# A change to a kernel

A Trainium2 kernel in Tile. Each change is traced through the code before it is run; then its result is given, and at the end why.

## The inputs

The reference program's inputs, by name, type and shape:

~~~text
x: float32 [4, 256, 256]
ctx_768: float32 [4, 4096, 192]
mask_BxS2_bf1: bool [4, 4096]
mask_BxS_bf1: bool [4, 256]
L0_xattn_Wq: float32 [256, 256]
L0_xattn_Wk: float32 [192, 256]
L0_xattn_Wv: float32 [192, 256]
L0_xattn_Wo: float32 [256, 256]
L0_attn_Wq: float32 [256, 512]
L0_attn_Wk: float32 [256, 512]
L0_attn_Wv: float32 [256, 512]
L0_attn_Wo: float32 [512, 256]
L0_ffn_gate_W: float32 [8, 256]
L0_ffn_gate_b: float32 [8]
L0_ffn_wi_W: float32 [1024, 256]
L0_ffn_wi_b: float32 [1024]
L0_ffn_wo_W: float32 [256, 1024]
L0_ffn_wo_b: float32 [256]
L0_ffn_lora_A: float32 [8, 4, 256]
L0_ffn_lora_B: float32 [8, 1024, 4]
L1_xattn_Wq: float32 [256, 128]
L1_xattn_Wk: float32 [192, 128]
L1_xattn_Wv: float32 [192, 256]
L1_xattn_W_film_in: float32 [256, 512]
L1_xattn_b_film_in: float32 [512]
L1_xattn_W_film_out: float32 [256, 512]
L1_xattn_b_film_out: float32 [512]
L1_xattn_g_norm_in: float32 [256]
L1_xattn_b_norm_in: float32 [256]
L1_xattn_g_norm_out: float32 [256]
L1_xattn_b_norm_out: float32 [256]
L1_xattn_g_ffn: float32 [256]
L1_xattn_b_ffn: float32 [256]
L1_xattn_W1: float32 [256, 1024]
L1_xattn_b1: float32 [1024]
L1_xattn_W2: float32 [1024, 256]
L1_xattn_b2: float32 [256]
L1_xattn_log_dt: float32 [256]
L1_xattn_A_re: float32 [256, 64]
L1_xattn_A_im: float32 [256, 64]
L1_xattn_C_re: float32 [256, 64]
L1_xattn_C_im: float32 [256, 64]
L1_xattn_D_skip: float32 [256]
L1_xattn_mod_gate: float32 []
L1_attn_Wq: float32 [256, 256]
L1_attn_bq: float32 [256]
L1_attn_Wk: float32 [256, 256]
L1_attn_bk: float32 [256]
L1_attn_Wv: float32 [256, 256]
L1_attn_bv: float32 [256]
L1_attn_Wp: float32 [256, 256]
L1_attn_bp: float32 [256]
L1_ffn_weight: float32 [256, 256]
L1_ffn_bias: float32 [256]
L1_ffn_delta_w: float32 [256, 8]
L1_ffn_delta_act: float32 [1]
~~~

## The kernel

This version passes the check below. Parts that the changes do not touch are left out, as marked.

~~~python
import math
from contextlib import ExitStack
from functools import partial
import numpy as np
import concourse.bass as bass
import concourse.tile as tile
from concourse import mybir
from concourse.masks import make_identity
F32 = mybir.dt.float32
BF16 = mybir.dt.bfloat16
I32 = mybir.dt.int32
U32 = mybir.dt.uint32
U8 = mybir.dt.uint8
AF = mybir.ActivationFunctionType
ALU = mybir.AluOpType
AX = mybir.AxisListType
PSUM = bass.MemoryType.PSUM
P = 128
B, S, D = 4, 256, 256
NB = B * 2
G, DC = 4096, 192
GT = G // P
# ... lines 23 to 66 left out
def layernorm(c, pool, out, src, n=NB):
# ... lines 68 to 78 left out
def to_channels(c, psum, out, src, n=NB, gain=None, bias=None):
    nc = c.nc
    for k in range(2):
        for i0 in range(0, n, 4):
            m = min(4, n - i0)
            ps = psum.tile([P, 512], F32, tag="mm", name="ps_t")
            for i in range(m):
                nc.tensor.transpose(ps[:, i * P : (i + 1) * P], src[:, i0 + i, k * P : (k + 1) * P], c.ident)
            dst = out[:, k, i0 * P : (i0 + m) * P]
            if gain is not None:
                nc.vector.tensor_scalar(dst, ps[:, : m * P], gain[:, k : k + 1], bias[:, k : k + 1], ALU.mult, ALU.add)
# ... lines 90 to 93 left out
def normed_channels(c, pool, psum):
    xnT = pool.tile([P, 2, B * S], F32, tag="xnT", name="xnT")
    with c.tc.tile_pool(name="norm", bufs=1) as tmp:
        xn = tmp.tile([P, NB, D], F32, tag="xn", name="xn")
# ... lines 98 to 109 left out
def add_projected(c, psum, b, ons, wo, bias=None):
    nc = c.nc
    n = len(ons)
    for tt in range(2):
# ... lines 114 to 120 left out
        if bias is not None:
            nc.gpsimd.tensor_tensor(xi, xi, bias, ALU.add)
def l0_xattn_weights(c, pool):
    w = Ctx()
    w.wk = load_kk(c, pool, "x0_wk", c.nc.scalar)
    w.mu = pool.tile([64, S], U8, tag="mu", name="mu")
# ... lines 127 to 131 left out
def mask_rows(c, pool, mu):
    nc = c.nc
    mf = pool.tile([64, S], F32, tag="mf", name="mf")
    nc.vector.tensor_scalar(mf, mu, 1.0, BIG, ALU.subtract, ALU.mult)
# ... lines 136 to 139 left out
def context_keys(c, pool, b, c4, queue=None):
    t = pool.tile([P, 1536], F32, tag="ctxT", name="ctxT")
    (queue or c.nc.sync).dma_start(t, c.a["ctxT"][b, c4])
    return t
def load_kk(c, pool, name, queue=None):
# ... lines 145 to 148 left out
    for i in range(2):
        queue.dma_start(t[64 * i : 64 * i + 64, 1, :], c.a[name][P:DC, :])
    return t
def l0_xattn(c, w):
# ... lines 153 to 155 left out
    with ExitStack() as es:
        one = es.enter_context(tc.tile_pool(name="x0_one", bufs=1))
        ring = es.enter_context(tc.tile_pool(name="x0_ring", bufs=7, space=PSUM))
        acc = es.enter_context(tc.tile_pool(name="x0_acc", bufs=1, space=PSUM))
        two = es.enter_context(tc.tile_pool(name="x0_two", bufs=2))
# ... lines 161 to 163 left out
        for i in range(2):
            kt = one.tile([P, 2, G], F32, tag=f"kt{i}", name=f"kt{i}")
            kts.append(kt)
            v = one.tile([P, GT * 8 * W + 16], F32, tag=f"v{i}", name=f"v{i}")
            vs.append(v)
            m = one.tile([P, 2, P], F32, tag=f"mexp{i}", name=f"mexp{i}")
            mexps.append(m)
# ... lines 171 to 175 left out
        def keys(b, gp):
            gs = slice(gp * P, (gp + 1) * P)
            for c4 in range(4):
                ctxT = context_keys(c, two, b, c4, nc.scalar if (b, gp) == (0, 0) else nc.sync)
                pss = [bank("ps_k0"), bank("ps_k1")]
                for j, ps in enumerate(pss):
                    nc.tensor.matmul(ps, w.wk[:, 0, gs], ctxT[:, j * 512 : (j + 1) * 512], start=True, stop=False)
                for j, ps in enumerate(pss):
                    hs = slice(64 * j, 64 * j + 64)
                    nc.tensor.matmul(ps, w.wk[hs, 1, gs], ctxT[hs, 1024:1536], start=False, stop=True)
                ks = two.tile([P, 2, 512], F32, tag="ks", name="ks")
                for j, ps in enumerate(pss):
                    nc.scalar.copy(ks[:, j, :], ps)
                for i in range(2):
                    for h in range(4):
                        r = 64 * i + 16 * h
                        nc.sync.dma_start(
                            kts[gp][32 * h : 32 * h + 16, i, c4 * 1024 : (c4 + 1) * 1024],
                            ks[r : r + 16].rearrange("p j n -> p (j n)"),
                        )
                yield
        def values(b, gp):
            v = vs[gp]
            gs = slice(gp * P, (gp + 1) * P)
            for c4 in range(4):
                ctxT = context_keys(c, two, b, c4)
                pss = [bank("ps_v0"), bank("ps_v1")]
                for i in range(4):
                    ks = slice(i * P, (i + 1) * P)
                    for j, ps in enumerate(pss):
                        k0 = j * 512 + i * P
                        nc.tensor.matmul(ps[:, ks], ctxT[:, k0 : k0 + P], w.wv[:, 0, gs], start=True, stop=False)
                    for j, ps in enumerate(pss):
# ... lines 209 to 216 left out
                for j, ps in enumerate(pss):
                    n0 = (8 * c4 + 4 * j) * 8
                    o = v[:, n0 * W : (n0 + 32) * W].rearrange("p (n d) -> p n d", d=W)
                    nc.scalar.copy(o[:, :, 0:16], ps.rearrange("p (n d) -> p n d", d=16))
                yield
# ... lines 222 to 224 left out
        for v, m in zip(vs, mexps):
# ... lines 226 to 231 left out
        def queries(u):
            b, g = divmod(u, 4)
            ps = bank("ps_q")
            for k in range(2):
                nc.tensor.matmul(
                    ps[:, :S],
                    w.wq[:, k, g * P : (g + 1) * P],
                    xnT[:, k, b * S : (b + 1) * S],
                    start=(k == 0),
                    stop=(k == 1),
                )
            q = two.tile([P, S], F32, tag="qa", name="qa")
            nc.vector.tensor_scalar(q, ps[:, :S], 0.25, c.cols[:, 3:4], ALU.mult, ALU.add)
            qas[u] = q
            mxs[u] = two.tile([P, 2, 4, 8], F32, tag="mx", name="mx")
        def with_largest(u):
            mexp = mexps[u % 2]
            nc.vector.tensor_reduce(
                mexp.rearrange("p t (h r) -> p t h r", r=32)[:, :, :, 16], mxs.pop(u), AX.X, ALU.max, negate=True
# ... lines 251 to 255 left out
            nc.vector.tensor_tensor(qb, ps[:, :S], qas.pop(u), ALU.add)
            qbs[u] = qb
        o_pss, late = {}, []
        def sums(k):
            if not late:
                return
            u, n, ew = late.pop(0)
# ... lines 263 to 277 left out
        def finish(u):
            b, g = divmod(u, 4)
            on = one.tile([P, S], F32, tag=f"on{g}", name=f"on{g}")
            attn_finish(c, two, ring, o_pss.pop(u)[:, :S], on)
            ons.append(on)
# ... lines 283 to 285 left out
        def step(s, a):
            ew = {}
            for hp in range(2):
# ... lines 289 to 320 left out
                if s:
                    weigh(1)
                    for h, ps in ts.items():
                        e = two.tile([P, 2, S], F32, tag=f"e{h}", name=f"e{h}")
                        nc.scalar.activation(e, ps.rearrange("p (k n) -> p k n", k=2), AF.Exp)
                        ew[h] = e
                if a:
                    for h, ps in ta.items():
                        nc.vector.tensor_reduce(mxs[u][:, tt, h, ch : ch + 1], ps, AX.X, ALU.max)
                sums(hp)
            if s:
                late.extend((s[0], 2 * s[1] + k, ew) for k in range(2))
        n = 16 * 16
        projections = {}
        for u in range(14):
            nb, ngp = divmod(u // 2 + 1, 2)
            projections[u] = (keys, values)[u % 2](nb, ngp), nb, ngp
        first_keys, first_values = keys(0, 0), values(0, 0)
        queries(0)
        for t in range(-LEAD, n):
            if t < 0:
                i = t + LEAD
                if i < 16 and i % 4 == 0:
                    next(first_keys, None)
                if i % 4 == 2 or i == 17:
                    next(first_values, None)
            u, kp = divmod(t, 16)
            ua, ka = divmod(t + LEAD, 16)
            if ua < 16 and ka == 0 and ua > 0:
                queries(ua)
# ... lines 351 to 353 left out
            if u in projections:
# ... lines 355 to 357 left out
                if kp % 3 == 0:
                    next(steps, None)
        for _ in range(2):
            sums(0)
def ctx_channels(c, psum, out, cx):
    nc = c.nc
    ps = psum.tile([P, 512], F32, tag="mm", name="ps_c0")
    for i in range(4):
        nc.tensor.transpose(ps[:, i * P : (i + 1) * P], cx[:, i, 0:P], c.ident)
    nc.vector.tensor_copy(out[:, 0, :], ps)
    ps = psum.tile([P, 512], F32, tag="mm", name="ps_c1")
    for i in range(4):
        nc.tensor.transpose(ps[0:64, i * P : (i + 1) * P], cx[:, i, P:DC], c.ident)
# ... lines 371 to 379 left out
def l0_attn(c, w, beside):
    nc, tc = c.nc, c.tc
    with ExitStack() as es:
        big = es.enter_context(tc.tile_pool(name="a0_big", bufs=3, space=PSUM))
        psum = es.enter_context(tc.tile_pool(name="a0_ps", bufs=2, space=PSUM))
        two = es.enter_context(tc.tile_pool(name="a0_two", bufs=2))
        def bank(name):
            return psum.tile([P, 512], F32, tag="mm", name=name)
        def tokens(b):
            xn = two.tile([P, 2, D], F32, tag="xn", name="xn")
            layernorm(c, two, xn, c.x[:, 2 * b : 2 * b + 2, :], n=2)
            xnT = two.tile([P, 2, S], F32, tag="xnT", name="xnT")
            ps = bank("ps_t")
            for k in range(2):
                for i in range(2):
                    nc.tensor.transpose(
                        ps[:, k * S + i * P : k * S + (i + 1) * P], xn[:, i, k * P : (k + 1) * P], c.ident
                    )
            nc.vector.tensor_copy(xnT.rearrange("p k n -> p (k n)"), ps)
            vn = two.tile([P, 2, 512], F32, tag="vn", name="vn")
            for tt in range(2):
                ps = bank("ps_v")
                for k in range(2):
                    nc.tensor.matmul(
                        ps, xnT[:, k, tt * P : (tt + 1) * P], w.wv[:, k, :], start=(k == 0), stop=(k == 1)
                    )
                nc.scalar.copy(vn[:, tt, :], ps)
            return xnT, vn
        def queries_keys(xnT, g):
            ps = bank("ps_qk")
            for i, wt in enumerate((w.wq, w.wk)):
# ... lines 411 to 428 left out
        def masked_scores(lhs, rhs, which, name):
            s = two.tile([P, 4, S + P], F32, tag=name, name=name)
            pss = [big.tile([P, 2, 512], F32, tag="big", name="ps_s") for _ in range(2)]
# ... lines 432 to 442 left out
            for j, ps in enumerate(pss):
                nc.vector.tensor_tensor(s[:, 2 * j : 2 * j + 2, :], ps[:, :, 0 : S + P], m, ALU.mult)
            return s
        def summed(terms, name, scale=None):
            ps = bank("ps_" + name)
            n = len(terms)
            for tt in range(2):
                for j, (values, scores) in enumerate(terms):
                    for h in range(4):
                        hs = slice(32 * h, 32 * h + 32)
                        nc.tensor.matmul(
                            ps[hs, tt * P : S],
                            values[:, tt, hs],
                            scores[:, h, tt * S : S + tt * P],
# ... lines 457 to 465 left out
        def first_half(u):
            b, g = divmod(u, 4)
            if g == 0:
                rows[b] = tokens(b)
# ... lines 470 to 482 left out
        late = first_half(0)
        oTs = []
        for u in range(16):
            nxt = first_half(u + 1) if u + 1 < 16 else None
            for _ in range(2):
                next(beside, None)
            oTs.append(second_half(u, *late))
            late = nxt
# ... lines 491 to 493 left out
        for _ in beside:
            pass
# ... lines 496 to 506 left out
def l0_ffn(c, w):
    nc, tc = c.nc, c.tc
    with ExitStack() as es:
        one = es.enter_context(tc.tile_pool(name="f0_one", bufs=1))
        psum = es.enter_context(tc.tile_pool(name="f0_ps", bufs=4, space=PSUM))
        xnT = normed_channels(c, one, psum)
        two = es.enter_context(tc.tile_pool(name="f0_two", bufs=2))
        ps = psum.tile([P, NB, 40], F32, tag="mm", name="ps_g")
        for i in range(NB):
# ... lines 516 to 519 left out
        logits = one.tile([P, NB, 8], F32, tag="logits", name="logits")
        nc.vector.tensor_tensor(logits, ps[:, :, 0:8], w.bg.unsqueeze(1).to_broadcast([P, NB, 8]), ALU.add)
        low = one.tile([P, NB, 32], F32, tag="low", name="low")
        nc.scalar.copy(low, ps[:, :, 8:40])
        top = one.tile([P, NB, 8], F32, tag="top", name="top")
        idx = one.tile([P, NB, 8], U32, tag="idx", name="idx")
        for i in range(NB):
            nc.vector.max(top[:, i, :], logits[:, i, :])
            nc.vector.max_index(idx[:, i, :], top[:, i, :], logits[:, i, :])
        first = one.tile([P, NB], F32, tag="first", name="first")
        nc.vector.tensor_copy(first, idx[:, :, 0])
        hot = one.tile([P, NB, 8], F32, tag="hot", name="hot")
        nc.vector.tensor_tensor(
            hot,
            w.iota.unsqueeze(1).to_broadcast([P, NB, 8]),
            first.unsqueeze(2).to_broadcast([P, NB, 8]),
            ALU.is_equal,
        )
        kept = one.tile([P, NB, 32], F32, tag="kept", name="kept")
        nc.vector.tensor_tensor(
            kept.rearrange("p n (e r) -> p (n e) r", r=4),
            low.rearrange("p n (e r) -> p (n e) r", r=4),
            hot.rearrange("p n e -> p (n e)").unsqueeze(2).to_broadcast([P, NB * 8, 4]),
            ALU.mult,
        )
        keptT = one.tile([32, B * S], F32, tag="keptT", name="keptT")
        for half in range(2):
            ps = psum.tile([P, 512], F32, tag="mm", name="ps_kt")
            for i in range(4):
                nc.tensor.transpose(ps[0:32, i * P : (i + 1) * P], kept[:, half * 4 + i, :], c.ident)
            nc.scalar.copy(keptT[:, half * 512 : (half + 1) * 512], ps[0:32, :])
        for half in range(2):
            ts = slice(half * 512, (half + 1) * 512)
            hT = two.tile([P, 8, 512], F32, tag="hT", name="hT")
            for j in range(8):
# ... lines 555 to 559 left out
                nc.scalar.activation(hT[:, j, :], ps, AF.Relu, bias=w.bi[:, j : j + 1])
            for i in range(4):
# ... lines 562 to 566 left out
                xi = c.x[:, half * 4 + i, :]
# ... lines 568 to 573 left out
def nearest(nc, out, x, scale):
    nc.vector.tensor_scalar(out, x, scale, MAGIC, ALU.mult, ALU.add)
    nc.vector.tensor_scalar(out, out, MAGIC, None, ALU.subtract)
def exp_less(c, pool, x, less, shape, tag):
    nc = c.nc
    t = {n: pool.tile(shape, F32, tag=f"{tag}_{n}", name=f"{tag}_{n}") for n in ("x", "k", "r", "p", "o")}
# ... lines 580 to 590 left out
def cmul(v, out, a, b, tmp):
# ... lines 592 to 594 left out
    v.tensor_tensor(o0, o0, tmp, ALU.subtract)
# ... lines 596 to 598 left out
def s4d_kernel(c, pool, psum):
# ... lines 600 to 609 left out
    for half in range(2):
        nc.sync.dma_start(ldt[64 * half : 64 * half + 64, :], c.a["s4_ldt"][half].partition_broadcast(64))
# ... lines 612 to 617 left out
    yield
# ... lines 619 to 630 left out
    yield
# ... lines 632 to 652 left out
    yield
# ... lines 654 to 662 left out
    for lev in range(8):
# ... lines 664 to 676 left out
        yield
    sums = new("sums", [P, 2, 16, 16])
    for g0 in range(0, 16, 4):
        pss = [psum.tile([P, 512], F32, tag="mm", name="ps_sn") for _ in range(2)]
        for g in range(4):
            for i in range(2):
                for half, ps in enumerate(pss):
                    hs = slice(64 * half, 64 * half + 64)
# ... lines 685 to 691 left out
        for half, ps in enumerate(pss):
            t = new("kept", [P, 4, P])
            v.tensor_tensor(t, ps.rearrange("p (g n) -> p g n", g=4), own.unsqueeze(1).to_broadcast([P, 4, P]), ALU.mult)
            v.tensor_reduce(
                sums[:, half, g0 : g0 + 4, :].rearrange("p g a -> p (g a)"),
                t.rearrange("p g (a e) -> p (g a) e", e=8),
                AX.X,
                ALU.add,
            )
        yield
    out = new("out", [32, 8, S])
    for a0 in range(0, 16, 4):
        ps = psum.tile([P, 512], F32, tag="mm", name="ps_st")
        for a in range(4):
            nc.tensor.transpose(
                ps[0:32, a * P : (a + 1) * P], sums.rearrange("p h g a -> p (h g) a")[:, :, a0 + a], c.ident
# ... lines 708 to 712 left out
        yield
    v.tensor_tensor(out[:, :, 0], out[:, :, 0], skip, ALU.add)
    for half in range(2):
        nc.sync.dma_start(
            c.kern[:, half, :].rearrange("(g e) l -> g e l", e=8), out[16 * half : 16 * half + 16, :, :]
        )
def l1_context_keys(c, es):
    nc, tc = c.nc, c.tc
    w = Ctx()
    one = es.enter_context(tc.tile_pool(name="x1_kt", bufs=1))
    two = es.enter_context(tc.tile_pool(name="x1_ks", bufs=2))
    w.psum = es.enter_context(tc.tile_pool(name="x1_ps", bufs=1, space=PSUM))
    w.wk = load_kk(c, one, "x1_wku")
    w.wq = load_k(c, one, "x1_wq4")
    w.keep = load(c, one, "x1_keep", [P, NB], dt=U8)
    w.kts = [one.tile([P, 4, G // 4], F32, tag=f"kt{i}", name=f"kt{i}") for i in range(2)]
    w.mask = one.tile([P, G // 4], BF16, tag="mask", name="mask")
    nc.vector.memset(w.mask, 0.0)
    w.pick = one.tile([P, B, P], BF16, tag="pick", name="pick")
    for b in range(B):
        nc.sync.dma_start(w.mask[b:P:32, :], c.mrowb[b].rearrange("(j k) -> j k", j=4))
        nc.vector.tensor_copy(w.pick[:, b, :], c.cols[:, 5 + b : 6 + b].to_broadcast([P, P]))
    def keys(b):
        kt = w.kts[b % 2]
        for c4 in range(4):
            ctxT = context_keys(c, two, b, c4)
            for j in range(2):
                hs = slice(64 * j, 64 * j + 64)
                ps = w.psum.tile([P, 512], F32, tag="mm", name="ps_k")
                nc.tensor.matmul(ps, w.wk[:, 0, :], ctxT[:, j * 512 : (j + 1) * 512], start=True, stop=False)
                nc.tensor.matmul(ps, w.wk[hs, 1, :], ctxT[hs, 1024:1536], start=False, stop=True)
                ks = two.tile([P, 512], F32, tag="ks", name="ks")
                nc.scalar.copy(ks, ps)
                for h in range(4):
                    nc.sync.dma_start(
                        kt[32 * c4 : 32 * c4 + 32, h, j * 512 : (j + 1) * 512], ks[32 * h : 32 * h + 32, :]
                    )
                yield
    w.keys = keys
    return w
def l1_context(c, w):
    nc, tc = c.nc, c.tc
    units = [(b, tt, h) for b in range(B) for tt in range(2) for h in range(4)]
    psum = w.psum
    with ExitStack() as es:
        one = es.enter_context(tc.tile_pool(name="x1_one", bufs=1))
        acc = es.enter_context(tc.tile_pool(name="x1_acc", bufs=1, space=PSUM))
        pst = es.enter_context(tc.tile_pool(name="x1_pt", bufs=2, space=PSUM))
# ... lines 761 to 771 stand in the diff
            nc.sync.dma_start(c.xt[:, 2 * b : 2 * b + 2, :], xt)
            xT = one.tile([P, 2, S], F32, tag="xT", name="xT")
            ps = psum.tile([P, 512], F32, tag="mm", name="ps_t")
            for k in range(2):
                for i in range(2):
                    nc.tensor.transpose(
                        ps[:, k * S + i * P : k * S + (i + 1) * P], xt[:, i, k * P : (k + 1) * P], c.ident
                    )
            nc.vector.tensor_copy(xT.rearrange("p k n -> p (k n)"), ps)
            return xT
        def queries(xT):
            q = one.tile([P, 4, S], F32, tag="q", name="q")
            for h in range(0, 4, 2):
                ps = psum.tile([P, 2, S], F32, tag="mm", name="ps_q")
                for j in range(2):
                    for k in range(2):
                        nc.tensor.matmul(
                            ps[:, j, :],
                            w.wq[:, k, (h + j) * P : (h + j + 1) * P],
                            xT[:, k, :],
                            start=(k == 0),
                            stop=(k == 1),
                        )
                nc.vector.tensor_scalar(q[:, h : h + 2, :], ps, 32.0 ** -0.5, None, ALU.mult)
            return q
        qs, cxs = {}, {}
# ... lines 798 to 812 stand in the diff
                for j in range(4):
                    rs = slice(32 * j, 32 * j + 32)
                    nc.tensor.matmul(pss[j // 2][:, j % 2, :], w.pick[rs, b, :], w.mask[rs, cs], start=True, stop=False)
                for j in range(4):
                    rs = slice(32 * j, 32 * j + 32)
                    nc.tensor.matmul(
                        pss[j // 2][:, j % 2, :],
                        qs[b][rs, h, tt * P : (tt + 1) * P],
                        kt[rs, h, cs],
                        start=False,
                        stop=True,
                    )
# ... lines 825 to 870 stand in the diff
                        for h, (e, diag) in enumerate(es):
                            nc.tensor.matmul(
                                ps[:, i * P : (i + 1) * P],
                                e[c4][:, half, i * P : (i + 1) * P],
                                diag,
                                start=(h == 0),
                                stop=(h == 3),
# ... lines 878 to 915 stand in the diff
                if tt == 0 and b > 0:
# ... lines 917 to 933 stand in the diff
    with c.tc.If(flag > 0):
        l1_context_general(c)
def l1_context_general(c):
    nc, tc = c.nc, c.tc
    w = Ctx()
    with ExitStack() as es:
        one = es.enter_context(tc.tile_pool(name="x1_one", bufs=1))
        big = es.enter_context(tc.tile_pool(name="x1_big", bufs=2, space=PSUM))
        psum = es.enter_context(tc.tile_pool(name="x1_ps", bufs=2, space=PSUM))
        acc = es.enter_context(tc.tile_pool(name="x1_acc", bufs=2, space=PSUM))
        w.wq = load_k(c, one, "x1_wq")
        w.wk = load_k192(c, one, "x1_wk")
        w.keep = load(c, one, "x1_keep", [P, NB], dt=U8)
        out = one.tile([P, NB, DC], F32, tag="cn", name="cn")
        xT = one.tile([P, 2, B * S], F32, tag="xT", name="xT")
        with tc.tile_pool(name="xg_xt", bufs=1) as tmp:
            xt = tmp.tile([P, NB, D], F32, tag="xt", name="xt")
            nc.sync.dma_start(xt, c.xt)
            to_channels(c, psum, xT, xt)
        two = es.enter_context(tc.tile_pool(name="x1_two", bufs=2))
        keep = one.tile([P, NB], F32, tag="keep", name="keep")
        nc.vector.tensor_copy(keep, w.keep)
        qzs = []
        for i in range(2):
            q = one.tile([P, 4, S], F32, tag=f"qz{i}", name=f"qz{i}")
            nc.gpsimd.memset(q, 0.0)
            for h in range(4):
                r = 64 * (h % 2) + 32
                nc.gpsimd.memset(q[r : r + 1, h, :], 1.0)
            qzs.append(q)
        def load_ctx(b):
            cx = two.tile([P, GT, DC], F32, tag="cx", name="cx")
            for ch in range(8):
                nc.sync.dma_start(
                    cx[:, ch * 4 : (ch + 1) * 4, :],
                    c.a["ctx"][b, ch * 512 : (ch + 1) * 512, :].rearrange("(n p) c -> p n c", p=P),
                )
            return cx
        def keys_queries(b, cx):
            kts = [one.tile([P, G], F32, tag=f"kt{g}", name=f"kt{g}") for g in range(2)]
            for ch in range(8):
                cs = slice(ch * 512, (ch + 1) * 512)
                mu = two.tile([P, 512], U8, tag="mu", name="mu")
                nc.sync.dma_start(mu, c.a["gmask"][b, cs].partition_broadcast(P))
                mb = two.tile([P, 512], F32, tag="mb", name="mb")
                nc.vector.tensor_scalar(mb, mu, 1.0, c.cols[:, 4:5], ALU.subtract, ALU.mult)
                ctxT = two.tile([P, 2, 512], F32, tag="ctxT", name="ctxT")
                ctx_channels(c, psum, ctxT, cx[:, ch * 4 : (ch + 1) * 4, :])
# ... lines 982 to 987 left out
            for g in range(2):
                ps = psum.tile([P, 512], F32, tag="mm", name="ps_q")
                for k in range(2):
                    nc.tensor.matmul(
                        ps[:, :S],
                        w.wq[:, k, g * P : (g + 1) * P],
                        xT[:, k, b * S : (b + 1) * S],
# ... lines 995 to 1001 left out
        units = [(b, tt, h) for b in range(B) for tt in range(2) for h in range(4)]
        cxs, kts = {0: load_ctx(0)}, {}
        def scores(u):
            b, tt, h = units[u]
            if (tt, h) == (0, 0):
                kts[b] = keys_queries(b, cxs[b])
            if (tt, h) == (0, 1) and b + 1 < B:
                cxs[b + 1] = load_ctx(b + 1)
            sc = two.tile([P, G], F32, tag="sc", name="sc")
            for c2 in range(4):
                ps = big.tile([P, 2, 512], F32, tag="big", name="ps_s")
                for j in range(2):
                    ch = 2 * c2 + j
                    nc.tensor.matmul(
                        ps[:, j, :],
                        qzs[b % 2][:, h, tt * P : (tt + 1) * P],
                        kts[b][h // 2][:, ch * 512 : (ch + 1) * 512],
                        start=True,
                        stop=True,
                    )
                nc.scalar.copy(sc[:, c2 * 1024 : (c2 + 1) * 1024], ps)
            return sc
        def chosen(u, sc):
            b, tt, h = units[u]
            top = two.tile([P, 32], F32, tag="top", name="top")
            wk = two.tile([P, G], F32, tag="wk", name="wk")
            neg = two.tile([P, 1], F32, tag="neg", name="neg")
            src = sc
            for r in range(4):
                t8 = top[:, 8 * r : 8 * r + 8]
                nc.vector.max(t8, src)
                if r == 0:
                    nc.vector.tensor_scalar(neg, top[:, 0:1], -1.0, None, ALU.mult)
                nc.vector.match_replace(wk, t8, src, TAKEN)
                src = wk
            nc.scalar.activation(sc, sc, AF.Exp, bias=neg)
            e32 = two.tile([P, 32], F32, tag="e32", name="e32")
            nc.scalar.activation(e32, top, AF.Exp, bias=neg)
            nc.vector.scalar_tensor_tensor(wk, wk, TAKEN, sc, ALU.is_equal, ALU.mult)
            r = two.tile([P, 1], F32, tag="r", name="r")
            nc.vector.tensor_reduce(r, e32, AX.X, ALU.add)
            nc.vector.reciprocal(r, r)
            nc.vector.tensor_scalar(r, r, 0.25, keep[:, 2 * b + tt : 2 * b + tt + 1], ALU.mult, ALU.mult)
            return wk, r
        def gathered(u, wk, r):
            b, tt, h = units[u]
            ps_c = acc.tile([P, 512], F32, tag="acc", name="ps_c")
            for n0 in range(0, GT, 4):
# ... lines 1050 to 1052 left out
                wT = two.tile([P, 512], F32, tag="wT", name="wT")
                nc.scalar.copy(wT, ps)
                for i in range(4):
                    nc.tensor.matmul(
                        ps_c[:, :DC],
                        wT[:, i * P : (i + 1) * P],
                        cxs[b][:, n0 + i, :],
# ... lines 1060 to 1063 left out
            if h == 0:
                nc.vector.tensor_scalar(o, ps_c[:, :DC], r, None, ALU.mult)
            else:
                nc.vector.scalar_tensor_tensor(o, ps_c[:, :DC], r, o, ALU.mult, ALU.add)
        sc = scores(0)
        late = None
        for u in range(len(units)):
            nxt = scores(u + 1) if u + 1 < len(units) else None
            got = chosen(u, sc)
            if late:
                late()
            late = partial(gathered, u, *got)
            sc = nxt
        late()
        nc.sync.dma_start(c.cn, out)
# ... lines 1079 to 1094 left out
def l1_ssm(c, w):
    nc, tc = c.nc, c.tc
    with ExitStack() as es:
        one = es.enter_context(tc.tile_pool(name="s1_one", bufs=1))
        two = es.enter_context(tc.tile_pool(name="s1_two", bufs=2))
        psum = es.enter_context(tc.tile_pool(name="s1_ps", bufs=8, space=PSUM))
        xt = one.tile([P, NB, D], F32, tag="xt", name="xt")
        nc.sync.dma_start(xt, c.xt)
        cn = one.tile([P, NB, DC], F32, tag="cn", name="cn")
        nc.sync.dma_start(cn, c.cn)
        kern = one.tile([P, 2, S], F32, tag="kern", name="kern")
        nc.sync.dma_start(kern, c.kern)
        cnT = one.tile([P, 2, B * S], F32, tag="cnT", name="cnT")
        for i0 in range(0, NB, 4):
            ctx_channels(c, psum, cnT[:, :, i0 * P : (i0 + 4) * P], cn[:, i0 : i0 + 4, :])
        vT = one.tile([P, 2, B * S], F32, tag="vT", name="vT")
        for k in range(2):
            ks = slice(k * P, (k + 1) * P)
            for half in range(2):
                ts = slice(half * 512, (half + 1) * 512)
# ... lines 1115 to 1130 left out
        xi = one.tile([P, NB, D], F32, tag="xi", name="xi")
        layernorm(c, one, xi, xt)
        for i in range(NB):
# ... lines 1134 to 1154 left out
        yh = one.tile([P, 2, 2, B, D], F32, tag="yh", name="yh")
        for f in range(2):
            for b in range(0, B, 2):
                pss = []
                for s in range(2):
# ... lines 1160 to 1165 left out
                    pss.append(ps)
                kc, ks = (kh[:, f, s, :].unsqueeze(1).to_broadcast([P, 2, D]) for s in range(2))
                for s, (k0, k1, op) in enumerate(((kc, ks, ALU.subtract), (ks, kc, ALU.add))):
# ... lines 1169 to 1173 left out
        for b in range(0, B, 2):
# ... lines 1175 to 1193 left out
        to_channels(c, psum, hT, xi, gain=w.gf, bias=w.bf)
        for half in range(2):
            ts = slice(half * 512, (half + 1) * 512)
            gT = two.tile([P, 8, 512], F32, tag="gT", name="gT")
            for j in range(8):
# ... lines 1199 to 1203 left out
                nc.scalar.activation(gT[:, j, :], ps, AF.Gelu, bias=w.b1[:, j : j + 1])
            for n in range(4):
                i = half * 4 + n
# ... lines 1207 to 1214 left out
        for i in range(NB):
# ... lines 1216 to 1219 left out
def l1_attn_weights(c, pool):
# ... lines 1221 to 1231 left out
    for i in range(3):
        if i < 2:
# ... lines 1234 to 1236 left out
            w.qk.append(t)
            t = pool.tile([P, 2, P], F32, tag=f"a1_mexp{i}", name=f"a1_mexp{i}")
            nc.gpsimd.memset(t, 0.0)
            w.mexp.append(t)
        t = pool.tile([P, 2, 16, 32], F32, tag=f"a1_v{i}", name=f"a1_v{i}")
        nc.gpsimd.memset(t[:, :, :, 16:32], 1.0)
        w.v.append(t)
    return w
def newton_rsqrt(c, pool, var, n):
# ... lines 1246 to 1252 left out
    for _ in range(3):
# ... lines 1254 to 1257 left out
def row_norm(c, pool, name, b):
# ... lines 1259 to 1266 left out
    for i in range(2):
        v.tensor_scalar(
            xn[:, i, :], c.x[:, 2 * b + i, :], mv[:, i, 0:1], rs[:, i : i + 1], ALU.subtract, ALU.mult
        )
    return xn
def l1_attn_ffn(c, w, wf, out):
# ... lines 1273 to 1275 left out
    with ExitStack() as es:
        one = es.enter_context(tc.tile_pool(name="a1_one", bufs=1))
        two = es.enter_context(tc.tile_pool(name="a1_two", bufs=2))
        ring = es.enter_context(tc.tile_pool(name="a1_sc", bufs=6, space=PSUM))
        mm = es.enter_context(tc.tile_pool(name="a1_mm", bufs=2, space=PSUM))
# ... lines 1281 to 1287 left out
        def turned(out, src):
            ps = bank("ps_t")
            for k in range(2):
                for i in range(2):
                    nc.tensor.transpose(
                        ps[:, k * S + i * P : k * S + (i + 1) * P], src[:, i, k * P : (k + 1) * P], c.ident
                    )
            nc.scalar.copy(out.rearrange("p k n -> p (k n)"), ps)
        def prepared(b):
# ... lines 1297 to 1302 left out
            yield
            parts = []
            for p in range(2):
# ... lines 1306 to 1316 left out
                t = two.tile([P, 2, S], F32, tag=f"part{p}", name=f"part{p}")
                for j in range(2):
                    n = 2 * j + p
                    nc.scalar.activation(t[:, j, :], ps[:, j * S : (j + 1) * S], AF.Identity, bias=w.qkb[:, n : n + 1])
                parts.append(t)
                if p == 0:
                    yield
            yield
            cos, sin = (w.rope[:, i : i + 1, :].to_broadcast([P, 2, S]) for i in range(2))
            xe, xo = parts
            for p, (a0, a1, op) in enumerate(((xe, xo, ALU.subtract), (xo, xe, ALU.add))):
# ... lines 1328 to 1335 left out
                if p == 0:
                    yield
# ... lines 1338 to 1342 left out
            yield
# ... lines 1344 to 1355 left out
        qbs, mxs, ews, ons = {}, {}, {}, {}
        def with_largest(u):
            b, g = divmod(u, 4)
            mx, mexp = mxs.pop(u), w.mexp[u % 2]
            rows = mexp.rearrange("p t (h r) -> p t h r", r=32)[:, :, :, 16]
            nc.vector.tensor_reduce(rows[:, 1, :], mx[:, :, 0:2], AX.X, ALU.max, negate=True)
# ... lines 1362 to 1368 left out
        def step(u, ua, hp):
            ts, ta = {}, {}
            for j in range(2):
                if u is not None:
                    ts[2 * hp + j] = ring.tile([P, 512], F32, tag="sc", name="ps_s")
                if ua is not None:
                    ta[2 - 2 * hp + j] = ring.tile([P, 512], F32, tag="sc", name="ps_a")
            for part in range(2):
                for h, ps in ts.items():
                    hs = slice(32 * h, 32 * h + 32)
                    k = w.qk[u // 4 % 2][hs, u % 4, 1, :]
                    t0 = part * P
                    nc.tensor.matmul(
                        ps[:, 2 * t0 : S + t0], k[:, t0 : t0 + P], qbs[u][hs, t0:S], start=(part == 0), stop=False
                    )
                for h, ps in ta.items():
                    hs = slice(32 * h, 32 * h + 32)
                    q, k = (w.qk[ua // 4 % 2][hs, ua % 4, i, :] for i in range(2))
                    t0, n = (P, S) if part == 0 else (0, P)
                    nc.tensor.matmul(
                        ps[:, part * S : part * S + n], q[:, t0 : t0 + P], k[:, 0:n], start=(part == 0), stop=False
                    )
            for h, ps in ts.items():
                diag = ps.rearrange("p (a n) -> p a n", n=S)[:, :, 0:P]
                nc.tensor.matmul(diag, identb, maskb[:, 1], start=False, stop=True)
                e = two.tile([P, N], F32, tag=f"e{h}", name=f"e{h}")
                nc.scalar.activation(e, ps[:, :N], AF.Exp, scale=0.25)
                ews[u, h] = e
            for h, ps in ta.items():
                nc.tensor.matmul(ps[:, P:N], identb, maskb[:, 0].rearrange("p a n -> p (a n)"), start=False, stop=True)
                nc.vector.tensor_reduce(
                    mxs[ua][:, h, :], ps[:, :N].rearrange("p (a n) -> p a n", n=P), AX.X, ALU.max
                )
        def sums(u):
# ... lines 1403 to 1405 left out
            for tt in range(2):
                for h in range(4):
                    hs = slice(32 * h, 32 * h + 32)
                    nc.tensor.matmul(
                        o_ps[hs, tt * P : S],
                        v[:, tt, 4 * g + h, :],
                        ews[u, h][:, tt * S : S + tt * P],
# ... lines 1413 to 1432 left out
        def mapped(xT, wt, b):
            ps = bank("ps_w")
            for tt in range(2):
                for k in range(2):
                    nc.tensor.matmul(
                        ps[:, tt * D : (tt + 1) * D], xT[:, k, tt * P : (tt + 1) * P], wt[:, k, :], start=(k == 0), stop=(k == 1)
# ... lines 1439 to 1441 left out
        def finished(b):
            onT = two.tile([P, 2, S], F32, tag="onT", name="onT")
            turned(onT, ons.pop(b))
            mapped(onT, w.wp, b)
            yield
# ... lines 1447 to 1450 left out
            yield
            yield from mxfp4(
                c, two, xn.rearrange("p j (n k) -> p (j n) k", k=32), 16, wf.factor[:, 16:17].to_broadcast([P, 16])
            )
            xT = two.tile([P, 2, S], F32, tag="xT", name="xT")
            turned(xT, xn)
            mapped(xT, wT, b)
            nc.sync.dma_start(out[:, 2 * b : 2 * b + 2, :], c.x[:, 2 * b : 2 * b + 2, :])
        for _ in prepared(0):
            pass
        wT = one.tile([P, 2, D], F32, tag="wT", name="wT")
        turned(wT, wf.w)
        todo, ends = [], []
        for t in range(-LEAD, 16):
            u = t if t >= 0 else None
            ua = t + LEAD if t + LEAD < 16 else None
            if t % 4 == 2 and t < 10:
                todo.append(prepared(t // 4 + 2))
            if ua is not None:
                mxs[ua] = two.tile([P, 4, 4], F32, tag="mx", name="mx")[:, :, 0:3]
            for hp in range(2):
                step(u, ua, hp)
                if hp == 0 and t > 0:
                    sums(t - 1)
                    if t % 4 == 0:
                        ends.append(finished(t // 4 - 1))
                for some in (todo, ends):
                    while some:
                        try:
                            next(some[0])
                            break
                        except StopIteration:
                            some.pop(0)
            if ua is not None:
                with_largest(ua)
        sums(15)
        for _ in finished(B - 1):
            pass
def l1_ffn_weights(c, pool):
# ... lines 1490 to 1498 left out
    for _ in mxfp4(c, pool, w.w.rearrange("p j (n k) -> p (j n) k", k=32), 16, w.factor[:, 0:16]):
        pass
# ... lines 1501 to 1511 left out
def mxfp4(c, pool, x, n, factor):
# ... lines 1513 to 1517 left out
    v.tensor_reduce(scale, x, AX.X, ALU.max, apply_absolute_value=True)
# ... lines 1519 to 1524 left out
    yield
# ... lines 1526 to 1528 left out
    yield
    v.tensor_tensor(x, x, t, ALU.add)
    v.tensor_tensor(x, x, t, ALU.subtract)
    v.tensor_tensor(x, x, scale.unsqueeze(2).to_broadcast(shape), ALU.mult)
def program(tc, a, out):
# ... lines 1534 to 1536 left out
    with ExitStack() as es:
        const = es.enter_context(tc.tile_pool(name="const", bufs=1))
        c.x = const.tile([P, NB, D], F32, tag="x", name="x")
        xv = a["x"].rearrange("b (t p) d -> p (b t) d", p=P)
        for i in range(0, NB, 2):
# ... lines 1542 to 1547 left out
        dram = es.enter_context(tc.tile_pool(name="dram", bufs=1, space=bass.MemoryType.DRAM))
        c.mrow = dram.tile([B, G], F32, tag="mrow", name="mrow")
        c.mrowb = dram.tile([B, G], BF16, tag="mrowb", name="mrowb")
        c.kern = dram.tile([P, 2, S], F32, tag="kern", name="kern")
        c.xt = dram.tile([P, NB, D], F32, tag="xt", name="xt")
        c.qk = dram.tile([B, 4, 2, 8, 4, 2 * S], F32, tag="qk", name="qk")
        c.cn = dram.tile([P, NB, DC], F32, tag="cn", name="cn")
        with tc.tile_pool(name="w_a0", bufs=1) as pool_a0:
# ... lines 1556 to 1559 left out
            pool_f0 = es.enter_context(ExitStack())
            w_f0 = l0_ffn_weights(c, pool_f0.enter_context(tc.tile_pool(name="w_f0", bufs=1, side="right")))
            with tc.tile_pool(name="s4", bufs=1, side="right") as pool:
                l0_attn(c, w_a0, partial(s4d_kernel, c, pool))
        with ExitStack() as stack:
            w = l1_context_keys(c, stack)
            for _ in w.keys(0):
                pass
# ... lines 1568 to 1571 left out
        right = es.enter_context(tc.tile_pool(name="w_a1", bufs=1, side="right"))
        with tc.tile_pool(name="w_s1", bufs=1) as pool:
# ... lines 1574 to 1582 left out
def _arrays(i):
# ... lines 1584 to 1591 left out
    for b in range(B):
# ... lines 1593 to 1607 left out
    ctxT = i["ctx_768"].transpose(0, 2, 1).reshape(B, DC, 4, 2, 512)
    ctxT = np.concatenate(
        [ctxT[:, 0:P].transpose(0, 2, 1, 3, 4).reshape(B, 4, P, 1024), ctxT[:, P:].transpose(0, 2, 3, 1, 4).reshape(B, 4, P, 512)], 3
# ... lines 1611 to 1692 left out
~~~

## The check

Each version is built for the chip and then run in the instruction-level simulator with its race detector on. The run must end, and the outputs must be finite and agree with the reference within bounds. A version can fail by a data race, a semaphore race, a deadlock, NaN or inf, wrong values, a read of memory that it has not written, or a refusal by the build. The simulator fills memory that was never written with NaN and refuses most reads of bytes that still belong to an earlier tile. Tile gives a tile its slot at its first write; tiles of one tag take their slots in the order in which the code first writes them, while other ready work may be reordered; a deadlock over slots is found when the kernel is built.

## Change 1, to the kernel above

~~~diff
--- before.py
+++ after.py
@@ -761,11 +761,15 @@
         big = es.enter_context(tc.tile_pool(name="x1_big", bufs=2, space=PSUM))
         two = es.enter_context(tc.tile_pool(name="x1_two", bufs=2))
         four = es.enter_context(tc.tile_pool(name="x1_four", bufs=4))
+        ews = es.enter_context(tc.tile_pool(name="x1_e", bufs=1))
         scs = es.enter_context(tc.tile_pool(name="x1_sc", bufs=8))
-        ews = es.enter_context(tc.tile_pool(name="x1_e", bufs=16))
         keep = one.tile([P, NB], F32, tag="keep", name="keep")
         nc.vector.tensor_copy(keep, w.keep)
-        counts = one.tile([P, len(units), 4], F32, tag="counts", name="counts")
+        off = one.tile([P, NB], F32, tag="off", name="off")
+        tiles = [ews.tile([P, 2, 512], F32, tag=f"e{i}", name=f"e{i}") for i in range(16)]
+        def weights(u):
+            h, odd = u % 4, u // 4 % 2
+            return [tiles[4 * c4 + h if odd else 4 * h + c4] for c4 in range(4)]
         def tokens(b):
             xt = one.tile([P, 2, D], F32, tag="xt", name="xt")
             layernorm(c, one, xt, c.x[:, 2 * b : 2 * b + 2, :], n=2)
@@ -798,15 +802,16 @@
         def load_ctx(b):
             cxs[b] = []
             for c4 in range(4):
-                t = four.tile([P, 8, DC], F32, tag="cx", name="cx")
+                t = four.tile([P, 8, DC + 1], F32, tag="cx", name="cx")
+                nc.gpsimd.memset(t[:, :, DC : DC + 1], 1.0)
                 nc.sync.dma_start(
-                    t, c.a["ctx"][b, c4 * 1024 : (c4 + 1) * 1024, :].rearrange("(n p) c -> p n c", p=P)
+                    t[:, :, 0:DC], c.a["ctx"][b, c4 * 1024 : (c4 + 1) * 1024, :].rearrange("(n p) c -> p n c", p=P)
                 )
                 cxs[b].append(t)
         def scores(u):
             b, tt, h = units[u]
             kt = w.kts[b % 2]
-            sc = []
+            sc[u] = []
             for c2 in range(2):
                 cs = slice(c2 * 512, (c2 + 1) * 512)
                 pss = [big.tile([P, 2, 512], F32, tag="big", name="ps_s") for _ in range(2)]
@@ -825,46 +830,47 @@
                 for ps in pss:
                     t = scs.tile([P, 2, 512], F32, tag="sc", name="sc")
                     nc.scalar.copy(t, ps)
-                    sc.append(t)
-            return sc
-        def chosen(u, sc):
-            b, tt, h = units[u]
-            cand = two.tile([P, 32, 8], F32, tag="cand", name="cand")
-            for n in range(32):
+                    sc[u].append(t)
+                yield
+        sc, cands = {}, {}
+        def best(u, part):
+            if part == 0:
+                cands[u] = two.tile([P, 32, 8], F32, tag="cand", name="cand")
+            for n in range(16 * part, 16 * part + 16):
                 c4, i = divmod(n, 8)
-                nc.vector.max(cand[:, n, :], sc[c4][:, i // 4, (i % 4) * P : (i % 4 + 1) * P])
+                nc.vector.max(cands[u][:, n, :], sc[u][c4][:, i // 4, (i % 4) * P : (i % 4 + 1) * P])
+        def chosen(u):
             top = two.tile([P, 32], F32, tag="top", name="top")
-            flat = cand.rearrange("p n k -> p (n k)")
+            flat = cands.pop(u).rearrange("p n k -> p (n k)")
             for r in range(4):
                 t8 = top[:, 8 * r : 8 * r + 8]
                 nc.vector.max(t8, flat)
+                if r == 0:
+                    neg = two.tile([P, 1], F32, tag="neg", name="neg")
+                    nc.vector.tensor_scalar(neg, top[:, 0:1], -1.0, None, ALU.mult)
                 if r < 3:
                     nc.vector.match_replace(flat, t8, flat, TAKEN)
-            neg = two.tile([P, 1], F32, tag="neg", name="neg")
-            nc.vector.tensor_scalar(neg, top[:, 0:1], -1.0, None, ALU.mult)
-            e = []
-            for c4 in range(4):
-                t = ews.tile([P, 2, 512], F32, tag="e", name="e")
-                nc.scalar.activation(t, sc[c4], AF.Exp, bias=neg)
-                nc.vector.scalar_tensor_tensor(t, sc[c4], top[:, 31:32], t, ALU.is_ge, ALU.mult)
-                e.append(t)
+            for t, src in zip(weights(u), sc[u]):
+                nc.scalar.activation(t, src, AF.Exp, bias=neg)
             e32 = two.tile([P, 32], F32, tag="e32", name="e32")
             nc.scalar.activation(e32, top, AF.Exp, bias=neg)
+            return top, e32
+        def weighted(u, top, e32):
+            b, tt, h = units[u]
+            for t, src in zip(weights(u), sc.pop(u)):
+                nc.vector.scalar_tensor_tensor(t, src, top[:, 31:32], t, ALU.is_ge, ALU.mult)
             r = two.tile([P, 1], F32, tag="r", name="r")
             nc.vector.tensor_reduce(r, e32, AX.X, ALU.add)
             nc.vector.reciprocal(r, r)
             nc.vector.tensor_scalar(r, r, 0.25, keep[:, 2 * b + tt : 2 * b + tt + 1], ALU.mult, ALU.mult)
             diag = two.tile([P, P], F32, tag=f"diag{h}", name=f"diag{h}")
             nc.gpsimd.tensor_scalar(diag, c.ident, r, None, ALU.mult)
-            return e, diag
-        def counted(u, e):
-            for c4 in range(4):
-                t = one.tile([P, 2, 512], U8, tag="sign", name="sign")
-                nc.scalar.activation(t, e[c4], AF.Sign, accum_out=counts[:, u, c4 : c4 + 1])
+            return weights(u), diag
         def gathered(b, tt, es):
             ps_c = acc.tile([P, 512], F32, tag="acc", name="ps_c")
             n = 0
             for c4 in range(4):
+                wTs = []
                 for half in range(2):
                     ps = pst.tile([P, 512], F32, tag="pt", name="ps_w")
                     for i in range(4):
@@ -878,38 +884,38 @@
                             )
                     wT = two.tile([P, 512], F32, tag="wT", name="wT")
                     nc.scalar.copy(wT, ps)
+                    wTs.append(wT)
+                yield
+                for half, wT in enumerate(wTs):
                     for i in range(4):
                         t, j = c4 % 2 * 2 + half, c4 // 2 * 4 + i
                         nc.tensor.matmul(
-                            ps_c[:, :DC], wT[:, i * P : (i + 1) * P], cxs[b][t][:, j, :], start=(n == 0), stop=(n == 31)
+                            ps_c[:, : DC + 1], wT[:, i * P : (i + 1) * P], cxs[b][t][:, j, :], start=(n == 0), stop=(n == 31)
                         )
                         n += 1
-                    yield
+                yield
             o = two.tile([P, DC], F32, tag="o", name="o")
             nc.scalar.copy(o, ps_c[:, :DC])
-            nc.sync.dma_start(c.cn[:, 2 * b + tt, :], o)
-        xT = tokens(0)
-        qs[0] = queries(xT)
+            i = 2 * b + tt
+            nc.vector.tensor_tensor(off[:, i : i + 1], ps_c[:, DC : DC + 1], keep[:, i : i + 1], ALU.subtract)
+            nc.sync.dma_start(c.cn[:, i, :], o)
+        qs[0] = queries(tokens(0))
         load_ctx(0)
-        sc = {0: scores(0), 1: scores(1)}
+        for u in range(2):
+            for _ in scores(u):
+                pass
+        best(0, 0)
+        best(0, 1)
         group, late, more = [], iter(()), iter(())
+        n = len(units)
         for u, (b, tt, h) in enumerate(units):
-            for _ in range(3):
-                next(late, None)
-            group.append(chosen(u, sc.pop(u)))
-            if u + 2 < len(units):
-                if (u + 2) % 8 == 0:
-                    for _ in more:
-                        pass
-                    qs[b + 1] = queries(xT)
-                sc[u + 2] = scores(u + 2)
-            counted(u, group[-1][0])
-            if b + 1 < B:
-                if u % 8 == 3:
-                    xT = tokens(b + 1)
-                if u % 8 == 0:
-                    more = w.keys(b + 1)
-            next(more, None)
+            got = chosen(u)
+            if u + 1 < n:
+                best(u + 1, 0)
+            group.append(weighted(u, *got))
+            if u + 1 < n:
+                best(u + 1, 1)
+            next(late, None)
             if h == 3:
                 for _ in late:
                     pass
@@ -917,17 +923,28 @@
                     load_ctx(b)
                 late = gathered(b, tt, group)
                 group = []
+            if b + 1 < B and u % 8 == 6:
+                qs[b + 1] = queries(xT)
+            ahead = scores(u + 2) if u + 2 < n else iter(())
+            next(ahead, None)
+            next(late, None)
+            next(ahead, None)
+            if b + 1 < B:
+                if u % 8 == 0:
+                    more = w.keys(b + 1)
+                for _ in range(2 if u % 8 in (1, 3) else 1):
+                    next(more, None)
+                if u % 8 == 3:
+                    xT = tokens(b + 1)
         for _ in late:
             pass
-        sums = one.tile([P, len(units)], F32, tag="sums", name="sums")
-        nc.vector.tensor_reduce(sums, counts, AX.X, ALU.add)
         most = one.tile([P, 1], F32, tag="most", name="most")
-        nc.vector.tensor_reduce(most, sums, AX.X, ALU.max)
+        nc.vector.tensor_reduce(most, off, AX.X, ALU.max, apply_absolute_value=True)
         ps = psum.tile([P, 512], F32, tag="mm", name="ps_b")
         nc.tensor.transpose(ps[0:1, 0:P], most, c.ident)
         worst = one.tile([1, 1], F32, tag="worst", name="worst")
         nc.vector.tensor_reduce(worst, ps[0:1, 0:P], AX.X, ALU.max)
-        nc.vector.tensor_scalar(worst, worst, 32.5, None, ALU.is_gt)
+        nc.vector.tensor_scalar(worst, worst, 1e-5, None, ALU.is_gt)
         nc.vector.tensor_copy(c.bad, worst)
 def l1_context_again(c):
     flag = c.nc.values_load(c.bad, min_val=0, max_val=1)
~~~

### Trace

1. The hunks, in diff order.
- Pools: `ews` becomes `bufs=1` with sixteen tags `e0`..`e15`, created once as `tiles`; `weights(u)` picks four of them. `counts` goes, and `off` [P, 8] arrives.
- `load_ctx`: `cx` grows to [P, 8, 193]. GpSimd memsets column 192 to 1.0; the DMA fills columns 0..191.
- `scores` becomes a generator with two yields, filling `sc[u]`.
- `chosen` splits into `best(u, part)`, `chosen(u)` and `weighted(u, ...)`; `neg` moves into the loop.
- `counted` and its `sign` tile go.
- `gathered`: two `wT` per `c4` are held across a yield; `ps_c` is 193 columns wide; a vector subtract fills `off`.
- Main loop: the calls are reordered, and the `keys`, `tokens` and `queries` steps are re-timed.
- Tail: the flag is `max|off| > 1e-5`.

2. Weight tiles. These are no longer fresh allocations, so a write traced before an old read would destroy data silently. Is every old read traced first?
Even group (`tt`=0): unit h holds tiles 4h..4h+3, with `e[c4]` = tile 4h+c4. Odd group: unit h writes `tiles[4 * c4 + h]`. Unit 4 writes 0, 4, 8, 12, which are `e[0]` of all four old heads.
Nexts of `late` created at u=3: the `next(late, None)` between the two `next(ahead, None)` runs the c4=0 transposes (Y1). Iteration 4 begins with `chosen(4)`, whose `activation` overwrites exactly those tiles, already read.
Then u=4 runs M0 (c4=0 products) and T1 (c4=1 transposes). `chosen(5)` writes 1, 5, 9, 13, which are the old `e[1]`. u=5 runs M1 and T2; `chosen(6)` writes the old `e[2]`. u=6 runs M2 and T3; `chosen(7)` writes the old `e[3]`. u=7 runs M3, then the drain loop runs the output.

3. Odd to even: the odd group holds `e[c4]` of head h in tile 4c4+h. Unit 8 writes tiles 0..3, the old `e[0]` of all heads, and T0 was traced at u=7. The pattern repeats up to u=31, after which `for _ in late` finishes. `group` keeps the list that `weights(u)` returned, so each head is read under the right layout. The WAR edges come from Tile's access history. Closed by the transposed index.

4. Score tiles, `bufs=8`. `scores(0)` and `scores(1)` fill all eight slots. In iteration 0, `chosen(0)` reads `sc[0]` and `weighted(0)` pops it after its last read; only then does `scores(2)` write four more. In a middle trip, u=13, `sc[14]` was completed by the two nexts of `scores(14)` at u=12, so `best(14, 0)` and `best(14, 1)` read four existing tiles: n 0..15 uses c4 0 and 1, n 16..31 uses 2 and 3. At u=30 and 31 `ahead` is empty, and `best(32, ...)` is guarded by `u + 1 < n`. No slot waits on a later instruction.

5. `cand`, `top`, `neg`, `e32`, two slots each. `cands[u+1]` is first written after `chosen(u)` has popped `cands[u]`. Part 1 writes the same tile's groups 16..31 before `chosen(u+1)` reads the flat view. `neg` is written after the first `max` into `top[:, 0:8]`, and the exponentials follow the loop. All 32 columns of `top` are written before `e32` and `top[:, 31:32]` are used.

6. Keys. Are all eight chunks of `w.keys(b + 1)` traced before `scores` of the next batch reads `kts[(b+1) % 2]`? Chunks per u%8: 1, 2, 1, 2, 1, 1, giving running totals 1, 3, 4, 6, 7, 8. The eighth is traced at u%8=5. Each chunk's four DMAs precede its yield. At u%8=6 `ahead = scores(u + 2)` is the first read. The margin is exactly zero but sufficient. In the other direction, batch b-1's reads of that tile ended with `scores(8b-1)` at u=8b-3, before `more` starts at 8b.

7. `q` and `xT` have one slot each. `queries(xT)` at u%8=6 writes the new `q`; the last reader of the old one, `scores` of u%8=7, had both halves traced at u%8=5. `xT` is assigned at u%8=3 before its use at 6, and `tokens(0)` feeds `queries` directly for batch 0. The `mm` bank is filled and evacuated inside each call or chunk, so nothing holds it across a yield.

8. `gathered` resources. The two `ps_w` tiles are evacuated before Y1, leaving both `pst` slots free for the next pair. Two `wT` live across the yield, read by the products before the next pair is written: two slots suffice. `ps_c` has one slot, and `late` is drained before the next generator begins. PSUM totals are unchanged: `mm` 1, `acc` 1, `pt` 2, `big` 2×2, or 8 banks.
The diagonals have two slots per head; `weighted(u+8)` needs the one of u, whose group was drained at the end of the following group.

9. `cx` with the ones column. Is any column unwritten? Memset covers 192 and the DMA 0..191, in all four tiles of every `load_ctx`. Reload at u=11, 19, 27 follows the drain of the earlier batch's last `gathered`, so slots can be released. GpSimd's memset waits on products whose diagonals were issued earlier on GpSimd; no cycle forms. The memory is SBUF, legal for GpSimd.
The product writes 193 columns of one bank, under the 512 limit that the Trainium skill's PSUM page gives. `start` at n=0 and `stop` at n=31 cover all 193 columns, and no other group shares that bank.

10. `off`. `ps_c[:, 192:193]` is the only PSUM input of the `tensor_tensor`, `keep` being SBUF, so the PSUM page's limit of one PSUM tensor input for VectorE is met. ScalarE's `copy` reads the same bank; that page says even two reads collide, but Tile serializes two engines on one bank of a tensor. Eight generators write columns 0..7, all drained before the final reduction, so no NaN comes from an unwritten column.

11. Meaning of the flag. The column sums to 0.25·keep·(selected sum / top-32 sum) over four heads, hence `keep` when selections agree. Exponentials of the same scores with the same bias are the same function, so only reciprocal and accumulation rounding remains, of order 1e-6 at most for a sum near 1. Missed larger candidates or ties raise the sum. A wrongly raised flag only runs the general path; a missed excess is below about 1e-5 of weight. A fully masked row has `keep` 0 and gives 0 − 0. Neither side yields a clearly wrong output.

12. Names and space. `sc` and `cands` are bound before the first call that runs a body. The outer `n` is not touched by the local ones in `best` and `gathered`. `i` in `gathered` is rebound after its loops. Weight tiles remain 64 KiB per partition; `cx` adds 128 bytes, while `counts`, `sign` and `sums` release 512 + 1024 + 128. No overflow arises from this change.

13. Weighing. No fault was met. The riskiest new access is the in-place reuse of the fixed `e` tiles, closed by `tiles[4 * c4 + h if odd else 4 * h + c4]` together with the `next(late, None)` placed before the next `chosen`. The next riskiest is the exact key count, closed by `range(2 if u % 8 in (1, 3) else 1)`. The forecast is a pass, with residual doubt for builder rules on the 193-wide operand.

Verdict before the run: it passes the check (chance of passing: 88 in 100).

### Result

The version passed the check. It also gave the right result on a Trainium2 chip.

## Why change 1 passed

A near version read memory that it had not written, or went out of bounds:

~~~text
RuntimeError: Attempt to read data for sbuf tensor kt1_14340 (id: 1513) accessed memory that's potentially conflicting with
  - kt0_113 (line 165, 
~~~

From that version to this one:

~~~diff
--- before.py
+++ after.py
@@ -933,5 +933,6 @@
                 if u % 8 == 0:
                     more = w.keys(b + 1)
-                next(more, None)
+                for _ in range(2 if u % 8 in (1, 3) else 1):
+                    next(more, None)
                 if u % 8 == 3:
                     xT = tokens(b + 1)
~~~

The easiest place to break is the timing of the next batch's keys. `scores(u + 2)` at `u % 8 == 6` is the first reader of `kts[(b + 1) % 2]`, and each of its halves reads all four 32-row groups, `kt[rs, h, cs]`. `w.keys` yields eight chunks, two per `c4`, and chunk `c4` fills rows `32 * c4` to `32 * c4 + 31`. With `range(2 if u % 8 in (1, 3) else 1)` the running total is 1, 3, 4, 6, 7, 8 at `u % 8` = 0..5, so the eighth chunk is traced one iteration before the read.

The near version has a single `next(more, None)`, giving six chunks by then. At u=6, `scores(8)` reads `kt1` with rows 96..127 not yet written. The message names `kt1` against `kt0_113`, whose line fits `kt = one.tile([P, 2, G], F32, tag=f"kt{i}", name=f"kt{i}")` of `l0_xattn`; the bytes still belonged to that tile. The missing chunks are traced later, at u=6 and u=7, after the read.

The deciding rule is the check's, shown by the message: most reads of bytes that still belong to an earlier tile are refused, this one among them. That rows 96..127 are the refused bytes is likely; the message prints no rows.

The trace in hindsight. The forecast was right. Step 6 decided it: it counted the eight chunks, put the first read at u%8=6 and called the margin zero; the near version, two chunks short at that read, failed. No step that the forecast rests on is false. Step 4 has one order wrong: `sc.pop(u)` in `weighted` runs before its four last reads of those tiles, not after them, which is harmless because `scores(2)` is still traced after those reads. Step 11 rests on an estimate, rounding "of order 1e-6 at most", that no printed line computes; the pass shows only that the outputs stayed in bounds, not whether the general path ran. The pass settles step 13's doubt about the 193-wide operand, and the chip run agrees. Step 13 placed the fixed `e` tiles above the key count; the only failure shown is of the key count.

To carry over. Where a generator that fills a buffer is advanced in step with a loop and nothing drains it before its reader, as the removed `for _ in more:` did, add up the yields traced before the first read and compare them with the chunks that this read covers. A total that is only complete an iteration later is a read of unwritten or stale bytes.
